# Gated cross-attention followed by a top-two routed expert feed-forward layer

A Trainium2 kernel in raw Bass, and a series of changes to it. Each change is traced through the code, then its result is given.

The first half runs a software pipeline over head groups: PE, ACT, DVE, Pool and SP each execute the same sequence of steps through `all_steps`, and counting semaphores hand rows, PSUM banks and statistics from one engine to the next. It also routes each token to experts and scatters token entries into `list_d`. A table block then turns the expert counts into a list of 512-token blocks in `tab` and a round count in column `N_ROUNDS`. The second half loops over rounds of two blocks: SP loads ids and weights, Pool gathers rows and scatter-adds results, PE, ACT and DVE compute the expert layers, and double buffers indexed by `h` are guarded by semaphores such as `f_hold`, `f_w` and `f_rows`.

## The inputs

The reference program's inputs, by name, type and shape:

~~~text
x: float32 [16, 512, 512]
ctx_2048: float32 [16, 512, 1024]
itok_Bx1_68_817: int32 [16, 1]
g_xattn: float32 [1]
g_ffn: float32 [1]
L0_xattn_b: float32 [512]
L0_ffn_w1: float32 [8, 512, 256]
L0_ffn_b1: float32 [8, 256]
L0_ffn_w2: float32 [8, 256, 512]
L0_ffn_b2: float32 [8, 512]
L0_ffn_centroids: float32 [8, 512]
L0_ffn_w_route: float32 [8, 512]
~~~

## The kernel

This version passes the check below. Parts that the changes do not touch are left out, as marked.

~~~python
from contextlib import ExitStack
import concourse.bass as bass
from concourse import mybir
F32 = mybir.dt.float32
F32R = mybir.dt.float32r
I32 = mybir.dt.int32
ALU = mybir.AluOpType
ACT = mybir.ActivationFunctionType
AX = mybir.AxisListType
P = 128
HG = 4
STEPS_IN_BODY = 8
LN_EPS = 1e-5
NORM_EPS = 1e-12
MASK = -1e12
ROUND = float(3 << 22)
RSQRT_BITS = float(0x5F3759DF)
FAR = float(1 << 20)
class Step:
    def __init__(self, rnd, l, groups):
        self.rnd, self.l, self.groups = rnd, l, groups
    def on(self, off):
        return self.rnd is not None or 0 <= self.l + off < self.groups
    def count(self, per, off, k):
        v = per * (self.l + off) + k
        return v if self.rnd is None else self.rnd * (per * STEPS_IN_BODY) + v
    def batch(self, per, off, k):
        v = per * ((self.l + off) // 4) + k
        return v if self.rnd is None else self.rnd * (per * STEPS_IN_BODY // 4) + v
    def pair(self, per, off, k):
        v = per * ((self.l + off) // 2) + k
        return v if self.rnd is None else self.rnd * (per * STEPS_IN_BODY // 2) + v
    def bpair(self, per, off, k):
        v = per * ((self.l + off) // 8) + k
        return v if self.rnd is None else self.rnd * (per * STEPS_IN_BODY // 8) + v
    def g(self, off=0):
        return (self.l + off) % 4
TURNS = [("T0", 3), ("XT", -5), ("T1", 3), ("MT", 1), ("T2", 3), ("RK", -6), ("T3", 3), ("OT", -1),
         ("T4", 3), ("LG", -5), ("T5", 3), ("T6", 3), ("T7", 3)]
FIRST, LAST = -8, 7
RSQRT_STEPS = 13
# ... lines 42 to 53 left out
def turn_table(groups):
    table, k = {}, 0
    for n in range(FIRST, groups + LAST):
        for name, off in TURNS:
            if 0 <= n + off < groups:
                table[(n, name)] = k
                k += 1
    return table
def flamingo_kernel(nc, x, ctx_in, lens, g_xattn, g_ffn, b_in, w1, b1, w2, b2, cent, w_route, out):
    B, S, D = x.shape
    E, _, DE = w1.shape
    H = 16
    DH = D // H
    NG = H // HG
    NT = S // P
    G = B * NG
    TOK = B * S
    KD = D // P
    KE = DE // P
    CAP = TOK
    BLK = 512
    LIST = E * CAP
# ... lines 76 to 85 left out
    xn_d = nc.dram_tensor("xn_rows", (TOK, D), F32).ap()
    bm_d = nc.dram_tensor("bias_mask_rows", (B, 2, S), F32).ap()
    list_d = nc.dram_tensor("expert_lists", (LIST + BLK, 2), I32).ap()
    tab_d = nc.dram_tensor("block_table", (P, 2), I32).ap()
    outer = ExitStack()
    with outer:
        def keep(name, shape, dt=F32):
            return outer.enter_context(nc.sbuf_tensor(name, shape, dt))
        def sem(name):
            return outer.enter_context(nc.semaphore(name))
# ... lines 96 to 98 left out
        msum = keep("msum", [P, E])
        tab = keep("tab", [1, 2 * P + 5], I32)
        hold = keep("hold", [P, 9])
        N_ROUNDS = 2 * P + 4
        with ExitStack() as ctx:
            def sb(name, shape, dt=F32):
                return ctx.enter_context(nc.sbuf_tensor(name, shape, dt))
            def ps(name, shape):
                return ctx.enter_context(nc.psum_tensor(name, shape, F32))
# ... lines 108 to 157 left out
            with (nc.sbuf_tensor("len_i", [P, B], I32) as len_i,
                  nc.sbuf_tensor("len_f", [P, B], F32) as len_f,
                  nc.sbuf_tensor("len_c", [B, 2], I32) as len_c,
                  nc.sbuf_tensor("len_cf", [B, 2], F32) as len_cf,
                  nc.sbuf_tensor("kpos", [B, S], I32) as kpos,
                  nc.sbuf_tensor("b_split", [B, 2, S], F32R) as b_split,
                  nc.sbuf_tensor("gates_in", [P, 2], F32) as gates_in,
                  nc.sbuf_tensor("cn", [E, 3], F32) as cn,
                  nc.sbuf_tensor("empty", [P, LIST // P, 2], I32) as empty):
# ... lines 167 to 178 left out
                with nc.Block() as block:
                    @block.sync
                    def _(sp):
                        sp.dma_start(len_i[:, :], lens.rearrange("b a -> a b").to_broadcast([P, B])).then_inc(s_load, 16)
                        sp.dma_start(len_c[:, 0:1], lens).then_inc(s_load, 16)
                        sp.dma_start(b_row, b_in.rearrange("(a s) -> a s", a=1).to_broadcast([B, S])).then_inc(s_load, 16)
                        sp.dma_start(gates_in[:, 0:1], g_xattn.rearrange("(a s) -> a s", a=1).to_broadcast([P, 1])).then_inc(s_load, 16)
                        sp.dma_start(gates_in[:, 1:2], g_ffn.rearrange("(a s) -> a s", a=1).to_broadcast([P, 1])).then_inc(s_load, 16)
                        sp.dma_start(cen, cent).then_inc(s_load, 16)
                        sp.dma_start(wro, w_route).then_inc(s_load, 16)
                        sp.wait_ge(s_pool, 8)
                        sp.dma_start(list_d[0:LIST, :].rearrange("(p c) t -> p c t", p=P), empty[:, :, :]).then_inc(s_put, 16)
                        sp.dma_start(list_d[LIST:LIST + BLK, :].rearrange("(p c) t -> p c t", p=P),
                                     empty[:, 0:BLK // P, :]).then_inc(s_put, 16)
                        sp.wait_ge(s_dve, 12)
                        sp.dma_start(bm_d, b_split[:, :, :].bitcast(F32)).then_inc(s_put, 16)
                        sp.wait_ge(s_put, 48)
                    @block.gpsimd
                    def _(pool):
                        pool.memset(ident[:, :], 0.0).then_inc(s_pool, 1)
                        pool.memset(lower[:, :], 0.0).then_inc(s_pool, 1)
                        pool.memset(ones[:, :], 1.0).then_inc(s_pool, 1)
                        pool.memset(msum[:, :], 0.0).then_inc(s_pool, 1)
                        pool.iota(kpos[:, :], pattern=[[1, S]], base=0, channel_multiplier=0).then_inc(s_pool, 1)
                        pool.iota(eo_i[:, :], pattern=[[CAP, E]], base=-int(FAR), channel_multiplier=0).then_inc(s_pool, 1)
                        pool.iota(tok_i[:, :], pattern=[[0, 1]], base=0, channel_multiplier=1).then_inc(s_pool, 1)
                        pool.memset(empty[:, :, :], int(FAR)).then_inc(s_pool, 1)
                        pool.wait_ge(s_pool, 8)
                        pool.affine_select(out=ident[:, :], in_=ident[:, :], compare_op=ALU.not_equal, fill=1.0,
                                           base=0, pattern=[[-1, P]], channel_multiplier=1).then_inc(s_pool, 1)
                        pool.affine_select(out=lower[:, :], in_=lower[:, :], compare_op=ALU.is_ge, fill=1.0,
                                           base=0, pattern=[[-1, P]], channel_multiplier=1).then_inc(s_pool, 1)
                    @block.vector
                    def _(dve):
                        dve.memset(stA[96:P, :, :, :].bitcast(F32), 1.0)
                        dve.memset(stB[96:P, :, :, :].bitcast(F32), 1.0)
                        dve.wait_ge(s_load, 16 * 7)
                        dve.wait_ge(s_pool, 7)
                        dve.tensor_copy(len_f[:, :], len_i[:, :]).then_inc(s_dve, 1)
                        dve.tensor_copy(len_cf[:, 0:1], len_c[:, 0:1]).then_inc(s_dve, 1)
                        dve.tensor_copy(kpos_f, kpos[:, :]).then_inc(s_dve, 1)
                        dve.wait_ge(s_dve, 3)
                        dve.tensor_scalar(live[:, :], len_f[:, :], 1.0, None, ALU.is_ge).then_inc(s_dve, 1)
                        dve.tensor_scalar(len_cf[:, 1:2], len_cf[:, 0:1], 1.0, None, ALU.is_ge).then_inc(s_dve, 1)
                        dve.tensor_scalar(b_all, kpos_f, len_cf[:, 0:1], MASK, ALU.is_ge, ALU.mult).then_inc(s_dve, 1)
                        dve.tensor_tensor_reduce(cen2, cen, cen, 1.0, 0.0, ALU.mult, ALU.add,
                                                 cn[:, 0:1]).then_inc(s_dve, 1)
                        dve.wait_ge(s_dve, 7)
                        dve.tensor_tensor(kpos_f, b_all, b_row, ALU.add).then_inc(s_dve, 1)
                        dve.tensor_scalar(cn[:, 1:2], cn[:, 0:1], NORM_EPS * NORM_EPS, None, ALU.max).then_inc(s_dve, 1)
                        dve.wait_ge(s_dve, 9)
                        dve.tensor_scalar(b_all, kpos_f, len_cf[:, 1:2], None, ALU.mult).then_inc(s_dve, 1)
                        dve.wait_ge(s_dve, 10)
                        dve.tensor_copy(b_split[:, 0, :], b_all).then_inc(s_dve, 1)
                        dve.wait_ge(s_dve, 11)
                        dve.tensor_tensor(b_split[:, 1, :], b_all, b_split[:, 0, :].bitcast(F32),
                                          ALU.subtract).then_inc(s_dve, 1)
                        dve.tensor_copy(e_off[:, :], eo_i[:, :]).then_inc(s_dve, 1)
                        dve.tensor_copy(token[:, :], tok_i[:, :]).then_inc(s_dve, 1)
                        rsqrt(dve, cn[:, 0:1], cn[:, 2:3], cn[:, 1:2], s_dve, lambda k: 14 + k)
                        dve.tensor_scalar(cen2, cen, cn[:, 0:1], None, ALU.mult).then_inc(s_dve, 1)
                        dve.wait_ge(s_pe, 1)
                        dve.tensor_copy(routeT[:, :, :], psT[0][:, 0:KD * 2 * E].rearrange("p (k e) -> p k e", k=KD)).then_inc(s_dve, 1)
                    @block.scalar
                    def _(act):
                        act.wait_ge(s_load, 16 * 7)
                        act.activation(tanh_a[:, :], gates_in[:, 0:1], ACT.Tanh).then_inc(s_act, 1)
                        act.activation(tanh_f[:, :], gates_in[:, 1:2], ACT.Tanh).then_inc(s_act, 1)
                    @block.tensor
                    def _(pe):
                        pe.wait_ge(s_load, 16 * 7)
                        pe.wait_ge(s_pool, 10)
                        pe.wait_ge(s_dve, 15 + RSQRT_STEPS)
                        for k in range(KD):
                            pe.transpose(psT[0][:, 2 * E * k:2 * E * k + E], cen2[:, k * P:(k + 1) * P], ident[0:E, 0:E])
                            last = pe.transpose(psT[0][:, 2 * E * k + E:2 * E * k + 2 * E], wro[:, k * P:(k + 1) * P],
                                                ident[0:E, 0:E])
                        last.then_inc(s_pe, 1)
# ... lines 257 to 283 left out
            def turn_of(st, name, off=0):
                if st.rnd is None:
                    k = turns[(st.l + off, name)]
                    return k % 2, k // 2
                k = turns[(STEPS_IN_BODY + st.l + off, name)]
                return k % 2, st.rnd * (per_round // 2) + (k // 2 - per_round // 2)
            def put_turn(eng, st, name):
                i, before = turn_of(st, name)
                eng.wait_ge(s_took[i], before)
                return psT[i], s_turn[i]
            def take_turn(eng, st, name):
                i, before = turn_of(st, name)
                eng.wait_ge(s_turn[i], before + 1)
                return psT[i], s_took[i]
            def all_steps(eng, step):
                for n in range(FIRST, 8):
                    step(Step(None, n, G))
                with eng.Fori(1, G // STEPS_IN_BODY - 1) as rnd:
                    for l in range(STEPS_IN_BODY):
                        step(Step(rnd, l, G))
                for n in range(G - STEPS_IN_BODY, G + LAST):
                    step(Step(None, n, G))
# ... lines 306 to 357 left out
            def _(pool):
                def step(st):
                    if st.on(4):
                        r = st.l % 2
                        q3 = rowQ[:, r, :, :, :].rearrange("p i h c -> p (i h) c")
                        k3 = rowK[:, r, :, :, :].rearrange("p i h c -> p (i h) c")
                        pool.wait_ge(s_xg, st.count(4, 4, 4))
                        pool.wait_ge(s_hi, st.count(2, 4, 1))
                        pool.tensor_tensor(q3[:, :, 2 * DH:W3], xg[:, r, :, :].rearrange("p i (h c) -> p (i h) c", c=DH),
                                           q3[:, :, 0:DH].bitcast(F32), ALU.subtract).then_inc(s_lo, 1)
                        kpar = ((st.l + 4) // 4) % 2
                        ksrc = kin[:, kpar, :, st.g() * P:(st.g() + 1) * P]
                        pool.wait_ge(s_hi, st.count(2, 4, 2))
                        pool.tensor_tensor(rowK[:, r, :, :, DH:2 * DH], ksrc.rearrange("p i (h c) -> p i h c", c=DH),
                                           rowK[:, r, :, :, 0:DH].bitcast(F32), ALU.subtract).then_inc(s_lo, 1)
                    if st.on(-6):
                        r = st.l % 2
                        pool.wait_ge(s_disp, st.count(7, -6, 7))
                        if st.rnd is not None:
                            pool.tensor_tensor(hold[:, 3 + r:4 + r], ones[:, 0:1], ones[:, 0:1], ALU.add)
                        for e in range(E):
                            pool.indirect_dma_start(list_d, bass.IndirectOffsetOnAxis(ap=slot[:, r, e:e + 1], axis=0),
                                                    entry[:, r, e, :], None, bounds_check=LIST - 1,
                                                    oob_is_err=False).then_inc(s_list[r], 16)
                all_steps(pool, step)
                for i in range(2):
                    pool.wait_ge(s_list[i], 16 * E * (G // 2))
            @block.scalar
            def _(act):
                def evac_stack(st, k):
                    side, j, g = k % 2, k // 2, st.g(3)
                    if k == 0:
                        if st.rnd is not None or st.l >= 1:
                            act.wait_ge(s_qk, st.count(16, 0, 0))
                    bank, took = take_turn(act, st, f"T{k}")
                    dst = (stB, stA)[side]
                    act.activation(dst[0:W3, g, j, :], bank[0:W3, :], ACT.Copy).then_inc(took, 1)
                def step(st):
                    for s in range(16):
                        u, j = s // 4, s % 4
                        if st.on(0):
                            if j == 0 and (u >= 2 or st.rnd is not None or st.l >= 1):
                                act.wait_ge(s_pv, st.count(4, 0, u - 1))
                            act.wait_ge(s_qk, st.count(16, 0, s + 1))
                            act.activation(prob[:, u % 2, j, :], psS[j % 2][:, :], ACT.Exp).then_inc(s_exp, 1)
                        if j % 2 == 0 and st.on(3):
                            evac_stack(st, 2 * u + j // 2)
                        if s == 1 and st.on(-5):
                            bank, took = take_turn(act, st, "XT")
                            act.activation(xT[:, :, :].rearrange("p k t -> p (k t)"), bank[:, :], ACT.Copy).then_inc(took, 1)
                        if s == 3 and st.on(1):
                            if st.rnd is not None or st.l >= 0:
                                act.wait_ge(s_md[st.l % 2], st.pair(32, 0, 32))
                            bank, took = take_turn(act, st, "MT")
                            act.activation(mT[:, :], bank[0:2 * HG, :], ACT.Copy).then_inc(took, 1)
                        if s == 15 and st.on(-5):
                            act.wait_ge(s_route, st.count(5, -5, 5))
                            act.activation(expo[:, (st.l + 1) % 2, :], shifted[:, (st.l + 1) % 2, :], ACT.Exp).then_inc(s_gexp, 1)
                all_steps(act, step)
# ... lines 417 to 435 left out
                def turn_rows(st, k):
                    side, j = k % 2, k // 2
                    r = (st.l + 3) % 2
                    if k == 0:
                        pe.wait_ge(s_hi, st.count(2, 3, 2))
                        pe.wait_ge(s_lo, st.count(2, 3, 2))
                    bank, done = put_turn(pe, st, f"T{k}")
                    src = (rowQ, rowK)[side]
                    for i in range(NT):
                        last = pe.transpose(bank[0:W3, i * P:(i + 1) * P], src[:, r, i, j, :].bitcast(F32), ident[:, :])
                    last.then_inc(done, 1)
# ... lines 447 to 510 left out
            def _(dve):
                def ln2(st, part):
                    i, par = st.g(), ((st.l + 4) // 4) % 2
                    src = xres[:, par, i, :]
                    if part == 0:
# ... lines 516 to 519 left out
                        dve.wait_ge(s_ln2, st.count(LN2, -4, 1))
                        dve.memset(hold[:, 0:1], 0.0)
                        dve.bn_aggr(mvb[:, :], st6b[:, :]).then_inc(s_ln2, 1)
                        dve.wait_ge(s_ln2, st.count(LN2, -4, 2))
# ... lines 524 to 528 left out
                    else:
# ... lines 530 to 532 left out
                        dve.tensor_scalar(nrm[:, 0:1], nrm[:, 1:2], rsb[:, 0:1], NORM_EPS, ALU.mult, ALU.max)
                        dve.tensor_scalar(xn2[:, st.l % 2, :], src, mvb[:, 0:1], rsb[:, 0:1], ALU.subtract, ALU.mult).then_inc(s_ln2, 1)
                def route(st):
                    r = (st.l + 1) % 2
# ... lines 537 to 541 left out
                    dve.wait_ge(s_route, c(1))
                    b, before = turn_of(st, "LG")
                    dve.wait_ge(s_took[b], before + 1)
                    dve.scalar_tensor_tensor(out=logit[:, :], in0=lg[:, 0:E], scalar=gsum[:, 1:2], in1=lg[:, E:2 * E],
                                             op0=ALU.mult, op1=ALU.add).then_inc(s_route, 1)
                    dve.wait_ge(s_route, c(2))
                    dve.memset(hold[:, 1:2], 0.0)
                    dve.max(top8[:, :], logit[:, :]).then_inc(s_route, 1)
                    dve.wait_ge(s_route, c(3))
                    dve.tensor_scalar(mask[:, r, :], logit[:, :], top8[:, 1:2], None, ALU.is_ge).then_inc(s_route, 1)
                    dve.tensor_scalar(shifted[:, r, :], logit[:, :], top8[:, 0:1], None, ALU.subtract).then_inc(s_route, 1)
                def dispatch(st):
                    r = st.l % 2
                    c = lambda k: st.count(7, -6, k)
                    if st.rnd is not None or st.l - 6 >= 2:
                        dve.wait_ge(s_list[r], st.pair(16 * E, -6, 0))
                    if st.rnd is not None or st.l - 6 >= 1:
                        dve.wait_ge(s_disp, c(0))
                    dve.wait_ge(s_gexp, st.count(1, -6, 1))
                    dve.tensor_tensor_reduce(chosen[:, :], expo[:, r, :], mask[:, r, :], 1.0, 0.0, ALU.mult, ALU.add,
                                             gsum[:, 0:1]).then_inc(s_disp, 1)
                    bank, took = take_turn(dve, st, "RK")
                    dve.tensor_tensor(slot_f[:, :], bank[:, 0:E], e_off[:, :], ALU.add).then_inc(took, 1)
                    dve.wait_ge(s_disp, c(1))
                    dve.reciprocal(gsum[:, 0:1], gsum[:, 0:1]).then_inc(s_disp, 1)
                    b, before = turn_of(st, "RK")
                    dve.wait_ge(s_took[b], before + 1)
                    dve.tensor_tensor(slot_f[:, :], slot_f[:, :], mask[:, r, :], ALU.mult).then_inc(s_disp, 1)
                    dve.tensor_tensor(msum[:, :], msum[:, :], mask[:, r, :], ALU.add).then_inc(s_msum, 1)
                    dve.wait_ge(s_disp, c(2))
                    dve.tensor_scalar(entry[:, r, :, 1].bitcast(F32), chosen[:, :], gsum[:, 0:1], tanh_f[:, 0:1],
                                      ALU.mult, ALU.mult).then_inc(s_disp, 1)
                    dve.wait_ge(s_disp, c(3))
                    dve.tensor_scalar(slot[:, r, :], slot_f[:, :], FAR, None, ALU.add).then_inc(s_disp, 1)
                    dve.tensor_scalar(entry[:, r, :, 0], mask[:, r, :], 0.0, token[:, 0:1], ALU.mult, ALU.add).then_inc(s_disp, 1)
                    dve.wait_ge(s_disp, c(6))
                    dve.tensor_scalar(token[:, :], token[:, :], float(P), None, ALU.add).then_inc(s_disp, 1)
                def stats(st, i):
                    par = (st.l // 4) % 2
                    if i == 0:
                        dve.wait_ge(s_x[par], st.bpair(16, 8, 16))
                    dve.bn_stats(st6[:, i, :], xin[:, par, i, :]).then_inc(s_stat, 1)
                    dve.wait_ge(s_stat, st.batch(LN1, 8, 2 * i + 1))
                    dve.memset(hold[:, 2:3], 0.0)
                    dve.bn_aggr(mv[:, i, :], st6[:, i, :]).then_inc(s_stat, 1)
                    if i == NT - 1:
                        dve.wait_ge(s_stat, st.batch(LN1, 8, 8))
                        dve.tensor_copy(mean[:, par, :], mv[:, :, 0])
                        dve.tensor_scalar(varx[:, :], mv[:, :, 1], LN_EPS, None, ALU.add).then_inc(s_stat, 1)
                        dve.wait_ge(s_stat, st.batch(LN1, 8, 9))
                        rsqrt(dve, rstd[:, par, :], varx2[:, :], varx[:, :], s_stat, lambda k: st.batch(LN1, 8, 9 + k))
                        dve.tensor_scalar(rstd[:, par, :], rstd[:, par, :], live[:, bass.ds(st.batch(1, 8, 0), 1)],
                                          float(DH) ** -0.5, ALU.mult, ALU.mult).then_inc(s_stat, 1)
                def rows(st, part):
                    r, g, par = st.l % 2, st.g(), ((st.l + 4) // 4) % 2
                    if part == 0:
                        dve.wait_ge(s_stat, st.batch(LN1, 4, LN1))
                        if st.rnd is not None or st.l + 4 >= 2:
                            dve.wait_ge(s_lo, st.count(2, 3, 0))
                        for i in range(NT):
                            dve.tensor_scalar(xg[:, r, i, :], xin[:, par, i, g * P:(g + 1) * P], mean[:, par, i:i + 1],
                                              rstd[:, par, i:i + 1], ALU.subtract, ALU.mult).then_inc(s_xg, 1)
                    if part == 1:
                        if st.rnd is not None or st.l + 4 >= 2:
                            for name in ("T6", "T7"):
                                b, before = turn_of(st, name, -1)
                                dve.wait_ge(s_turn[b], before + 1)
                        dve.wait_ge(s_xg, st.count(4, 4, 4))
                        dst = rowQ[:, r, :, :, 0:2 * DH].rearrange("p i h (t c) -> p (i h) t c", t=2)
                        src = xg[:, r, :, :].rearrange("p i (h a c) -> p (i h) a c", a=1, c=DH).to_broadcast([P, NT * HG, 2, DH])
                        dve.tensor_copy(dst, src).then_inc(s_hi, 1)
                    if part == 2:
                        dve.wait_ge(s_k[par], st.bpair(16, 4, 16))
                        for t in (0, 2):
                            ins = dve.tensor_copy(rowK[:, r, :, :, t * DH:(t + 1) * DH],
                                                  kin[:, par, :, g * P:(g + 1) * P].rearrange("p i (h c) -> p i h c", c=DH))
                        ins.then_inc(s_hi, 1)
                def step(st):
                    for s in range(16):
                        if st.on(2):
                            if s == 0 and (st.rnd is not None or st.l + 2 >= 1):
                                dve.wait_ge(s_nm, st.count(2, 2, 0))
                            dve.wait_ge(s_m, st.count(16, 2, s + 1))
                            dve.tensor_reduce(mx[:, s // 4, s % 4:s % 4 + 1], psM[s % 2][:, :], AX.X, ALU.max).then_inc(s_mx, 1)
                        if s == 0 and st.on(4):
                            rows(st, 0)
                        if s == 1 and st.on(4):
# ... lines 629 to 658 left out
                    if st.on(2):
# ... lines 660 to 665 left out
                        dve.scalar_tensor_tensor(out=nm[:, :, 1, :], in0=mx[:, :, :], scalar=-1.0,
                                                 in1=nm[:, :, 0, :].bitcast(F32), op0=ALU.mult, op1=ALU.subtract).then_inc(s_nm, 1)
                all_steps(dve, step)
        with ExitStack() as ctx:
            def sb(name, shape, dt=F32):
                return ctx.enter_context(nc.sbuf_tensor(name, shape, dt))
            def ps(name, shape):
                return ctx.enter_context(nc.psum_tensor(name, shape, F32))
            NS = BLK // P
            w1s = sb("w1s", [P, 2, KD, DE])
            w2s = sb("w2s", [P, 2, KE, D])
            b1s = sb("b1s", [P, 2, KE])
            b2s = sb("b2s", [P, 2, D])
            ids = sb("ids", [P, 2, NS, 2], I32)
            rows = sb("rows_in", [P, 2, NS, D])
            xTb = sb("xTb", [P, 2, KD, BLK])
            hT = sb("hT", [P, 2, KE, BLK])
            ysum = sb("ysum", [P, 2, D])
            yout = sb("yout", [P, 2, NS, D])
            cnt = sb("cnt", [P, E])
            nblk = sb("nblk", [P, E])
            cum = sb("cum", [P, 2, E])
            qcol_i = sb("qcol_i", [P, 1], I32)
            qcol = sb("qcol", [P, 1])
            before = sb("before", [P, E])
            scr8 = sb("scr8", [P, E])
            place = sb("place", [P, 6])
            tab_i = sb("tab_i", [P, 2], I32)
            banks = [ps(f"bankb{i}", [P, 512]) for i in range(8)]
            psT, psH, psY = banks[0:2], banks[2:4], banks[4:8]
            t_pe = sem("table_counts")
            t_dve = sem("table_steps")
            t_pool = sem("table_iota")
            t_sp = sem("table_moved")
            with nc.Block() as block:
                @block.tensor
                def _(pe):
                    pe.matmul(psT[0][:, 0:E], ones[:, :], msum[:, :], start=True, stop=True).then_inc(t_pe, 1)
                @block.gpsimd
                def _(pool):
                    pool.iota(qcol_i[:, :], pattern=[[0, 1]], base=0, channel_multiplier=1).then_inc(t_pool, 1)
                @block.vector
                def _(dve):
                    done = 0
                    def then(ins):
                        nonlocal done
                        done += 1
                        ins.then_inc(t_dve, 1)
                        dve.wait_ge(t_dve, done)
                    dve.memset(rows[:, :, :, :], 0.0)
                    for t in range(2):
                        dve.memset(tab[0:1, 2 * (P + t):2 * (P + t) + 1], LIST)
                        dve.memset(tab[0:1, 2 * (P + t) + 1:2 * (P + t) + 2], E - 1)
                    dve.wait_ge(t_pe, 1)
                    dve.wait_ge(t_pool, 1)
                    then(dve.tensor_copy(qcol[:, :], qcol_i[:, :]))
                    then(dve.tensor_scalar(cnt[:, :], psT[0][:, 0:E], (BLK - 1) / 2.0, 1.0 / BLK, ALU.add, ALU.mult))
                    then(dve.tensor_scalar(cnt[:, :], cnt[:, :], ROUND, None, ALU.add))
                    then(dve.tensor_scalar(nblk[:, :], cnt[:, :], ROUND, None, ALU.subtract))
                    then(dve.tensor_copy(cum[:, 0, :], nblk[:, :]))
                    src = 0
                    for k in (1, 2, 4):
                        then(dve.tensor_copy(cum[:, 1 - src, 0:k], cum[:, src, 0:k]))
                        then(dve.tensor_tensor(cum[:, 1 - src, k:E], cum[:, src, k:E], cum[:, src, 0:E - k], ALU.add))
                        src = 1 - src
                    then(dve.tensor_scalar(before[:, :], cum[:, src, :], qcol[:, 0:1], None, ALU.is_le))
                    then(dve.tensor_reduce(place[:, 0:1], before[:, :], AX.X, ALU.add))
                    then(dve.tensor_tensor_reduce(scr8[:, :], before[:, :], nblk[:, :], 1.0, 0.0, ALU.mult, ALU.add,
                                                  place[:, 1:2]))
                    then(dve.tensor_tensor(place[:, 2:3], qcol[:, :], place[:, 1:2], ALU.subtract))
                    then(dve.tensor_scalar(place[:, 2:3], place[:, 2:3], float(BLK), None, ALU.mult))
                    then(dve.tensor_scalar(place[:, 3:4], place[:, 0:1], float(CAP), place[:, 2:3], ALU.mult, ALU.add))
                    then(dve.tensor_scalar(tab_i[:, 0:1], place[:, 3:4], float(LIST), None, ALU.min))
                    then(dve.tensor_scalar(tab_i[:, 1:2], place[:, 0:1], float(E - 1), None, ALU.min))
                    then(dve.tensor_scalar(place[:, 4:5], cum[:, src, E - 1:E], 0.5, 0.25, ALU.mult, ALU.add))
                    then(dve.tensor_scalar(place[:, 5:6], place[:, 4:5], ROUND, None, ALU.add))
                    then(dve.tensor_scalar(tab[0:1, N_ROUNDS:N_ROUNDS + 1], place[0:1, 5:6], ROUND, None, ALU.subtract))
                @block.sync
                def _(sp):
                    sp.wait_ge(t_dve, 19)
                    sp.dma_start(tab_d, tab_i[:, :]).then_inc(t_sp, 16)
                    sp.wait_ge(t_sp, 16)
                    sp.dma_start(tab[0:1, 0:2 * P], tab_d.rearrange("(a q) t -> a (q t)", a=1)).then_inc(t_sp, 16)
                    sp.wait_ge(t_sp, 32)
            f_ids = [sem(f"ids_loaded{i}") for i in range(2)]
            f_w = [sem(f"weights_loaded{i}") for i in range(2)]
            f_rows = [sem(f"rows_gathered{i}") for i in range(2)]
            f_add = [sem(f"rows_added{i}") for i in range(2)]
            f_hold = sem("pool_held")
            f_xt = sem("rows_turned")
            f_xs = sem("turned_taken")
            f_h = sem("hidden_ready")
            f_g = sem("gelu_done")
            f_y = sem("out_ready")
            f_s = sem("bias_added")
            f_o = sem("gate_applied")
            adds = [(f_hold, 6), (f_xt, 2 * KD), (f_xs, 2 * KD), (f_h, 2 * KE), (f_g, 2 * KE), (f_y, 2 * NS),
                    (f_s, 2 * NS), (f_o, 2 * NS)]
            with nc.Block() as block:
                @block.sync
                def _(sp):
                    for start_of, count in adds:
                        sp.sem_inc(start_of, count)
            def n_rounds(eng):
                return eng.value_load(tab[0:1, N_ROUNDS:N_ROUNDS + 1], min_val=1, max_val=P // 2)
            def rounds(eng):
                return eng.Fori(1, n_rounds(eng) + 1)
            with nc.Block() as block:
                @block.sync
                def _(sp):
                    def load(h, at):
                        start = sp.value_load(tab[0:1, bass.ds(at, 1)], min_val=0, max_val=LIST)
                        expert = sp.value_load(tab[0:1, bass.ds(at + 1, 1)], min_val=0, max_val=E - 1)
                        sp.dma_start(ids[:, h, :, :], list_d[bass.ds(start, BLK), :].rearrange("(c p) t -> p c t", p=P)).then_inc(f_ids[h], 16)
                        sp.dma_start(w1s[:, h, :, :], w1[bass.ds(expert, 1)].rearrange("a (k p) n -> p (a k) n", p=P)).then_inc(f_w[h], 16)
                        sp.dma_start(b1s[:, h, :], b1[bass.ds(expert, 1)].rearrange("a (k p) -> p (a k)", p=P),
                                     allow_slow_non_contiguous=True).then_inc(f_w[h], 16)
                        sp.dma_start(w2s[:, h, :, :], w2[bass.ds(expert, 1)].rearrange("a (k p) n -> p (a k) n", p=P)).then_inc(f_w[h], 16)
                        sp.dma_start(b2s[:, h, :], b2[bass.ds(expert, 1), :].to_broadcast([P, D])).then_inc(f_w[h], 16)
                    load(0, 0)
                    load(1, 2)
                    with rounds(sp) as r:
                        for h in range(2):
                            sp.wait_ge(f_hold, r * 6 + (3 * h + 3))
                            load(h, r * 4 + 2 * h)
                @block.gpsimd
                def _(pool):
                    def carry_wait():
                        pool.tensor_tensor(hold[:, 5:6], ones[:, 0:1], ones[:, 0:1], ALU.add).then_inc(f_hold, 1)
                    def gather(h):
                        for c in range(NS):
                            pool.indirect_dma_start(rows[:, h, c, :], None, xn_d,
                                                    bass.IndirectOffsetOnAxis(ap=ids[:, h, c, 0:1], axis=0),
                                                    bounds_check=TOK - 1, oob_is_err=False).then_inc(f_rows[h], 16)
                    pool.wait_ge(f_ids[0], 16)
                    gather(0)
                    with rounds(pool) as r:
                        for h in range(2):
                            pool.wait_ge(f_hold, r * 6 + 3 * h)
                            pool.wait_ge(f_ids[1 - h], r * 16 + 16 * h)
                            pool.wait_ge(f_xt, r * (2 * KD) + KD * h)
                            carry_wait()
                            gather(1 - h)
                            pool.wait_ge(f_hold, r * 6 + (3 * h + 1))
                            pool.wait_ge(f_o, r * (2 * NS) + (NS * h + NS))
                            carry_wait()
                            for c in range(NS):
                                pool.indirect_dma_start(out_rows, bass.IndirectOffsetOnAxis(ap=ids[:, h, c, 0:1], axis=0),
                                                        yout[:, h, c, :], None, bounds_check=TOK - 1, oob_is_err=False,
                                                        compute_op=ALU.add).then_inc(f_add[h], 16)
                            pool.wait_ge(f_hold, r * 6 + (3 * h + 2))
                            pool.wait_ge(f_add[h], r * (16 * NS))
                            carry_wait()
                    n = n_rounds(pool)
                    for h in range(2):
                        pool.wait_ge(f_ids[h], n * 16 + 16)
                        pool.wait_ge(f_w[h], n * 64 + 64)
                    pool.wait_ge(f_rows[0], n * (16 * NS) + 16 * NS)
                @block.tensor
                def _(pe):
                    with rounds(pe) as r:
                        for h in range(2):
                            pe.wait_ge(f_rows[h], r * (16 * NS))
                            for k in range(KD):
                                pe.wait_ge(f_xs, r * 8 + (4 * h + k - 1) if 4 * h + k >= 1 else r * 8)
                                for c in range(NS):
                                    last = pe.transpose(psT[k % 2][:, c * P:(c + 1) * P], rows[:, h, c, k * P:(k + 1) * P], ident[:, :])
                                last.then_inc(f_xt, 1)
                            pe.wait_ge(f_w[h], r * 64)
                            for m in range(KE):
                                if m == 0:
                                    pe.wait_ge(f_g, r * 4 + 2 * h)
                                for k in range(KD):
                                    if m == 0:
                                        pe.wait_ge(f_xs, r * 8 + (4 * h + k + 1))
                                    last = pe.matmul(psH[m][:, :], w1s[:, h, k, m * P:(m + 1) * P], xTb[:, h, k, :],
                                                     start=(k == 0), stop=(k == KD - 1))
                                last.then_inc(f_h, 1)
                            for m in range(KE):
                                pe.wait_ge(f_g, r * 4 + (2 * h + m + 1))
                                for c in range(NS):
                                    if m == 0:
                                        pe.wait_ge(f_s, r * 8 + (4 * h - 4 + c + 1) if h else r * 8)
                                    last = pe.matmul(psY[c][:, :], hT[:, h, m, c * P:(c + 1) * P], w2s[:, h, m, :],
                                                     start=(m == 0), stop=(m == KE - 1))
                                    if m == KE - 1:
                                        last.then_inc(f_y, 1)
                @block.scalar
                def _(act):
                    with rounds(act) as r:
                        for h in range(2):
                            for k in range(KD):
                                act.wait_ge(f_xt, r * 8 + (4 * h + k + 1))
                                if k == 0:
                                    act.wait_ge(f_h, r * 4)
                                act.activation(xTb[:, h, k, :], psT[k % 2][:, :], ACT.Copy).then_inc(f_xs, 1)
                            act.wait_ge(f_w[h], r * 64)
                            for m in range(KE):
                                act.wait_ge(f_h, r * 4 + (2 * h + m + 1))
                                if m == 0:
                                    act.wait_ge(f_y, r * 8)
                                act.activation(hT[:, h, m, :], psH[m][:, :], ACT.Gelu, bias=b1s[:, h, m:m + 1]).then_inc(f_g, 1)
                @block.vector
                def _(dve):
                    with rounds(dve) as r:
                        for h in range(2):
                            dve.wait_ge(f_w[h], r * 64)
                            dve.wait_ge(f_hold, r * 6 + (3 * h - 3))
                            for c in range(NS):
                                dve.wait_ge(f_y, r * 8 + (4 * h + c + 1))
                                dve.tensor_tensor(ysum[:, c % 2, :], psY[c][:, :], b2s[:, h, :], ALU.add).then_inc(f_s, 1)
                                dve.wait_ge(f_s, r * 8 + (4 * h + c + 1))
                                dve.tensor_scalar(yout[:, h, c, :], ysum[:, c % 2, :], ids[:, h, c, 1:2].bitcast(F32), None,
                                                  ALU.mult).then_inc(f_o, 1)
_INS = ['x', 'ctx_2048', 'itok_Bx1_68_817', 'g_xattn', 'g_ffn', 'L0_xattn_b', 'L0_ffn_w1', 'L0_ffn_b1',
        'L0_ffn_w2', 'L0_ffn_b2', 'L0_ffn_centroids', 'L0_ffn_w_route']
def kernel(**inputs):
# ... lines 883 to 888 left out
    for name in _INS:
        a = _np.ascontiguousarray(inputs[name])
        arrays[f"in_{name}_dram"] = a
        args.append(nc.dram_tensor(f"in_{name}_dram", a.shape, _mybir.dt.from_np(a.dtype), kind="ExternalInput").ap())
    shape = inputs['x'].shape
    args.append(nc.dram_tensor("out_0_dram", shape, _mybir.dt.float32, kind="ExternalOutput").ap())
    flamingo_kernel(nc, *args)
    r = _run(nc, [arrays], core_ids=[0])
    return r.results[0]["out_0_dram"]
~~~

## The check

Each version is built for the chip and then run in the instruction-level simulator with its race detector on. The run must end, and the outputs must be finite and agree with the reference within bounds. A version can fail by a data race (a PSUM bank conflict among them), a semaphore race, a deadlock, NaN or inf, wrong values, a read of memory that it has not written, or a refusal by the build. The simulator fills memory that was never written with NaN and refuses most reads of bytes that still belong to an earlier tile.

## Change 1, to the kernel above

This one passes the check and is taken as given; a later change starts from it.

~~~diff
--- before.py
+++ after.py
@@ -713,9 +713,6 @@
                         ins.then_inc(t_dve, 1)
                         dve.wait_ge(t_dve, done)
                     dve.memset(rows[:, :, :, :], 0.0)
-                    for t in range(2):
-                        dve.memset(tab[0:1, 2 * (P + t):2 * (P + t) + 1], LIST)
-                        dve.memset(tab[0:1, 2 * (P + t) + 1:2 * (P + t) + 2], E - 1)
                     dve.wait_ge(t_pe, 1)
                     dve.wait_ge(t_pool, 1)
                     then(dve.tensor_copy(qcol[:, :], qcol_i[:, :]))
~~~

## Change 2, on top of change 1

~~~diff
--- before.py
+++ after.py
@@ -736,7 +736,7 @@
                     then(dve.tensor_scalar(tab_i[:, 1:2], place[:, 0:1], float(E - 1), None, ALU.min))
                     then(dve.tensor_scalar(place[:, 4:5], cum[:, src, E - 1:E], 0.5, 0.25, ALU.mult, ALU.add))
                     then(dve.tensor_scalar(place[:, 5:6], place[:, 4:5], ROUND, None, ALU.add))
-                    then(dve.tensor_scalar(tab[0:1, N_ROUNDS:N_ROUNDS + 1], place[0:1, 5:6], ROUND, None, ALU.subtract))
+                    then(dve.tensor_scalar(tab[0:1, 2 * P:2 * P + 1], place[0:1, 5:6], ROUND, None, ALU.subtract))
                 @block.sync
                 def _(sp):
                     sp.wait_ge(t_dve, 19)
~~~

The change makes the last table step write the round count to column 2 * P of `tab` instead of column `N_ROUNDS`. Two things are to be checked: whether no `load` call reads column 2 * P as a list start, and whether the column of `tab` that `n_rounds` loads on each engine has been written with the round count.

`tab` is `keep("tab", [1, 2 * P + 5], I32)`, so its columns run from 0 to 260; `2 * P` is 256 and `N_ROUNDS` is 260. SP's `load(0, 0)` and `load(1, 2)` read columns 0 to 3, inside the 256 columns that `sp.dma_start(tab[0:1, 0:2 * P], ...)` fills. Every later `load(h, r * 4 + 2 * h)` stands inside `with rounds(sp) as r:`, which calls `n_rounds(eng)` first. No `load` therefore reaches column 256 before the round count has been loaded.

`n_rounds` still loads `tab[0:1, N_ROUNDS:N_ROUNDS + 1]`, column 260. In the version it starts from, the table block writes that column once, in its last `then`; that step now writes column 256, and the DMA ends at column 255. All 22 `then` steps still finish and `sp.wait_ge(t_dve, 19)` still passes, so nothing stops the engines earlier. SP, Pool, PE, ACT and DVE each open their loop with a load of column 260, four bytes the table block never wrote. On a chip the trip count would be whatever lies there.

Verdict: it reads memory that it has not written, or goes out of bounds.

Result: the version read memory that it had not written, or went out of bounds.

~~~text
RuntimeError: Attempt to read data for sbuf tensor tab (id: 10) accessed memory that's uninitialized
~~~

## Change 3, to the kernel above

~~~diff
--- before.py
+++ after.py
@@ -766,10 +766,9 @@
                 def _(sp):
                     for start_of, count in adds:
                         sp.sem_inc(start_of, count)
-            def n_rounds(eng):
-                return eng.value_load(tab[0:1, N_ROUNDS:N_ROUNDS + 1], min_val=1, max_val=P // 2)
             def rounds(eng):
-                return eng.Fori(1, n_rounds(eng) + 1)
+                n = eng.value_load(tab[0:1, N_ROUNDS:N_ROUNDS + 1], min_val=1, max_val=P // 2)
+                return eng.Fori(1, n + 1)
             with nc.Block() as block:
                 @block.sync
                 def _(sp):
@@ -816,11 +815,6 @@
                             pool.wait_ge(f_hold, r * 6 + (3 * h + 2))
                             pool.wait_ge(f_add[h], r * (16 * NS))
                             carry_wait()
-                    n = n_rounds(pool)
-                    for h in range(2):
-                        pool.wait_ge(f_ids[h], n * 16 + 16)
-                        pool.wait_ge(f_w[h], n * 64 + 64)
-                    pool.wait_ge(f_rows[0], n * (16 * NS) + 16 * NS)
                 @block.tensor
                 def _(pe):
                     with rounds(pe) as r:
~~~

The change folds `n_rounds` into `rounds` and removes the waits on `f_ids`, `f_w` and `f_rows[0]` that the Pool engine made after its loop. Two things are to be checked: whether the last `gather` into `rows[:, 0]` is complete before the kernel ends, and whether the last round's transfers by `load` into `ids` and the weight buffers are complete by then.

`gather(0)` is called once before the loop and once per round at `h` = 1. With n rounds, `f_rows[0]` receives 64(n + 1), while PE waits for at most 64n. Behind the last `gather(0)`, however, Pool issues the scatters of `h` = 1 and waits for `f_add[1]` at 64n. By the Trainium skill's DMA page, a GpSimd DMA posts from all 16 engines, and each post lands after that engine's earlier writes. The gather has landed by then.

`load` runs n + 1 times per `h`, giving `f_ids[h]` 16(n + 1) and `f_w[h]` 64(n + 1). PE, ACT and DVE wait for `f_w[h]` at `r * 64`, so at most 64n. Pool's `pool.wait_ge(f_ids[1 - h], r * 16 + 16 * h)` reaches 16n + 16 for `f_ids[0]` but only 16n for `f_ids[1]`.

Pool's final `carry_wait()` raises `f_hold` to 6n + 6; only that releases SP's last `load(1, ...)`. SP issues it and leaves the loop. Sixteen counts of `f_ids[1]` and 64 of each `f_w` are ordered before no engine's end, so they race with the program's end.

Verdict: it fails with a semaphore race.

Result: the version failed with a semaphore race.

~~~text
SemaphoreRace: The program ends on core 0 but no engine of the core is ordered after these semaphore increments. Wait for each on core 0 before the program ends (a plain Pool drain also waits for Pool's own DMAs):
  semaphore $151 ids_loaded1: SP (I-12733) (incremented it to 304)
  semaphore $152 weights_loaded0: SP (I-12684) (incremented it to 1168), SP (I-12689) (incremented it to 1184), SP (I-12690) (incremented it to 1200), SP (I-12695) (incremented it to 1216)
  semaphore $153 weights_loaded1: SP (I-12738) (incremented it to 1168), SP (I-12743) (incremented it to 1184), SP (I-12744) (incremented it to 1200), SP (I-12749) (incremented it to 1216)
~~~

## Change 4, to the kernel above

~~~diff
--- before.py
+++ after.py
@@ -788,6 +788,10 @@
                         for h in range(2):
                             sp.wait_ge(f_hold, r * 6 + (3 * h + 3))
                             load(h, r * 4 + 2 * h)
+                    n = n_rounds(sp)
+                    for h in range(2):
+                        sp.wait_ge(f_ids[h], n * 16 + 16)
+                        sp.wait_ge(f_w[h], n * 64 + 64)
                 @block.gpsimd
                 def _(pool):
                     def carry_wait():
@@ -816,11 +820,6 @@
                             pool.wait_ge(f_hold, r * 6 + (3 * h + 2))
                             pool.wait_ge(f_add[h], r * (16 * NS))
                             carry_wait()
-                    n = n_rounds(pool)
-                    for h in range(2):
-                        pool.wait_ge(f_ids[h], n * 16 + 16)
-                        pool.wait_ge(f_w[h], n * 64 + 64)
-                    pool.wait_ge(f_rows[0], n * (16 * NS) + 16 * NS)
                 @block.tensor
                 def _(pe):
                     with rounds(pe) as r:
~~~

The change moves the closing waits on `f_ids` and `f_w` from the Pool engine to the end of the sync engine's program and drops the wait on `f_rows[0]`. Two things are to be checked: whether the `load` calls bring `f_ids[h]` and `f_w[h]` to exactly the awaited counts, and whether the last `gather` into `rows[:, 0]` has finished when the kernel ends.

SP calls `load` for each `h` once before the loop and once in each of n rounds, n + 1 times. One call adds 16 to `f_ids[h]` and, with four weight and bias transfers, 64 to `f_w[h]`. The totals are 16n + 16 and 64n + 64, exactly what `sp.wait_ge(f_ids[h], n * 16 + 16)` and `sp.wait_ge(f_w[h], n * 64 + 64)` ask for, with n loaded from the column that set the trip count. Both waits follow the last `load` in SP's program, so they depend only on transfers already issued; SP ends after all of them have landed.

The last `gather(0)` is issued by Pool in round n at `h` = 1. Behind it Pool issues four scatters and waits for `f_add[1]` at `r * (16 * NS)`, 64n, the full total. The Trainium skill's DMA page states that a GpSimd DMA posts from all 16 engines and that each post lands only after that engine's earlier writes. The gather's rows and counts have landed when this wait passes. The dropped wait on `f_rows[0]` guarded nothing further.

Verdict: it passes the check.

Result: the version passed the check.
